# A change to a kernel

A Trainium2 kernel in raw Bass. Each change is traced through the code before it is run; then its result is given, and at the end why.

## The inputs

From the reference program:

~~~python
kernel_name = 'mk_vit_tower_cls_d2_tok_img512_r4_6ce8b3'
~~~

The reference program's inputs, by name, type and shape:

~~~text
x: float32 [64, 3, 224, 224]
cls_tok: float32 [1, 1, 128]
L0_tok_conv_w: float32 [768, 128]
L0_tok_conv_b: float32 [128]
L0_tok_cls_token: float32 [1, 1, 128]
L0_tok_pos_embed: float32 [1, 197, 128]
L0_tok_ln1_w: float32 [4, 128]
L0_tok_ln1_b: float32 [4, 128]
L0_tok_qkv_w: float32 [4, 128, 384]
L0_tok_qkv_b: float32 [4, 384]
L0_tok_proj_w: float32 [4, 128, 128]
L0_tok_proj_b: float32 [4, 128]
L0_tok_ln2_w: float32 [4, 128]
L0_tok_ln2_b: float32 [4, 128]
L0_tok_fc1_w: float32 [4, 128, 256]
L0_tok_fc1_b: float32 [4, 256]
L0_tok_fc2_w: float32 [4, 256, 128]
L0_tok_fc2_b: float32 [4, 128]
L0_tok_norm_w: float32 [128]
L0_tok_norm_b: float32 [128]
L0_attn_Wq: float32 [128, 128]
L0_attn_Wk: float32 [128, 128]
L0_attn_Wv: float32 [128, 128]
L0_ffn_Wg: float32 [128, 8]
L0_ffn_W1: float32 [8, 128, 512]
L0_ffn_b1: float32 [8, 512]
L0_ffn_W2: float32 [8, 512, 128]
L0_ffn_b2: float32 [8, 128]
L0_ffn_ln_g: float32 [128]
L0_ffn_ln_b: float32 [128]
L0_ffn_out_g: float32 [128]
L0_ffn_out_b: float32 [128]
L1_attn_basis: float32 [128, 128]
L1_attn_shared_q_w: float32 [128, 128]
L1_attn_shared_k_w: float32 [128, 128]
L1_attn_v_coeffs: float32 [128, 128]
L1_attn_o_coeffs: float32 [128, 128]
L1_attn_decay_logits: float32 [4]
L1_attn_out_scale: float32 []
L1_ffn_gate_w: float32 [128, 8]
L1_ffn_gate_b: float32 [8]
L1_ffn_w1: float32 [8, 128, 256]
L1_ffn_b1: float32 [8, 256]
L1_ffn_w2: float32 [8, 256, 128]
L1_ffn_b2: float32 [8, 128]
~~~

## The kernel

This version passes the check below. Parts that the changes do not touch are left out, as marked.

~~~python
from contextlib import ExitStack
from math import log, sqrt
# ... lines 3 to 9 stand in the diff
BATCH, CH, IMG, PATCH, D = 64, 3, 224, 16, 128
GRID = IMG // PATCH
DEPTH, HEADS, HD, MLP = 4, 8, 16, 256
TOK = GRID * GRID + 2
TT = TOK // 2
NB = 2
NG = 2
NC = NB * TOK
# ... lines 18 to 20 left out
E = 8
F0, F1 = 512 // D, 256 // D
HALF = PATCH // 2
XW = IMG - HALF
# ... lines 25 to 28 left out
RING = 6
LH = 4
# ... lines 31 to 41 left out
def constants():
# ... lines 43 to 53 left out
    c["mask_qk"] = np.stack([np.where(n > p + TT * t, -1e30, -n * lg * sqrt(D)) for t in range(2)], 1).astype(np.float32)
    c["mask_kq"] = np.stack([np.where(n < p + TT * t, -1e30, 0.0 * n) for t in range(2)], 1).astype(np.float32)
    c["key_decay"] = np.concatenate([-(p + TT * t) * lg for t in range(2)], 1).astype(np.float32)
# ... lines 57 to 67 stand in the diff
        after = add("act", "square", 0, WIDE_A, after)
    return add("dve", "scale", 0, WIDE_V, add("act", "rstd", 0, 0.99, add("pe", "stat", 0, LONG, after)))
def centered(add, after):
    after = add("act", "center_read", 0, 0.76, add("pe", "center", 0, LONG, after))
    return normalized(add, after, square=False)
def conv_ops(add, last, n):
    for b in range(NB):
        last = add("dve", "conv_h", b, 0.4, add("pe", "conv", b, 2.7, last))
    return last
def qkv_ops(add, last, n):
    prod = [add("pe", "qk", k, LONG, last) for k in range(4)]
    q = [add("act", "q_read", k, WIDE_A, prod[k]) for k in range(2)]
    vp = add("pe", "v", 0, 0.87, q[0])
# ... lines 81 to 92 stand in the diff
    return [add("dve", "q_shift", g, WIDE_V, rows) for g in range(2)][1]
def attn_ops(add, last, n):
# ... lines 95 to 101 stand in the diff
        if k == 4 * NB + 3:
            oread.append(add("act", "o_read", 0, READ_A, av[NB - 1]))
# ... lines 104 to 125 left out
    qb = [add("dve", "q_round", k, 0.27, q[k]) for k in range(2)]
# ... lines 127 to 149 left out
        st = add("pe", "st", i, 2 * SHORT, k, *d[i - 2:i - 1] if i >= 2 else [])
# ... lines 151 to 162 left out
    ring, hid, down, term = [], [], [], []
# ... lines 164 to 188 left out
def signals(kind, n):
# ... lines 190 to 200 stand in the diff
        "mlp": {"fc1_psum": 2, "hid": 2, "fc2_psum": 1, "h": 1},
        "tower_out": {"affine": 1, "h": 1},
        "retention": {"qk_psum": 2, "q": 2, "q_bf": 2, "v_psum": 1, "v": 1, "smax_psum": NB, "max": NB, "mt_hi": 1,
                      "mt": 1, "st_psum": NB, "exp": NB, "av_psum": 1, "sum_psum": 1, "log": 1, "rsum": 1,
                      "o_norm": 1, "h": 1},
        "linear": {"qk_psum": 2, "sq": 2, "stat_psum": 2, "floor": 2, "log": 2, "rstd": 2, "q": 1, "k": LH,
                   "v_psum": 1, "v": 1, "st_psum": LH * NB, "decayed": LH * NB, "av_psum": NB, "o": 1, "proj_psum": 1,
# ... lines 208 to 215 left out
    ops, at, last = [], {}, None
# ... lines 217 to 219 left out
        def add(engine, name, i, us, *follows):
            ops.append((engine, name, i, us, [f for f in follows if f is not None], kind, n, rnd, begins))
            return len(ops) - 1
        last = build(add)
        for name, k in signals(kind, n).items():
            at[name] = at.get(name, 0) + k
    for rnd in range(ROUNDS):
        step("conv", 0, rnd, lambda add: conv_ops(add, last, 0))
        for l in range(DEPTH):
            step("ln_h", l, rnd, lambda add: normalized(add, last))
            step("qkv", l, rnd, lambda add: qkv_ops(add, last, l))
# ... lines 231 to 261 left out
    free, table, order = {"pe": 0.0, "act": 0.0, "dve": 0.0}, None, []
# ... lines 263 to 277 left out
        start, g, e, need, _ = best
        i = queues[g][e].pop(0)
        free[e] = end[g][i] = start + ops[i][3]
# ... lines 281 to 284 left out
def tower_kernel(nc, x, conv_w, pos_t, vecs, w_qk, w_v, w_v_pad, w_p, w_fc1, w_fc2, w_ret, w_lin, coef, gates, gate_b,
                 decay_logits, m0_w1, m0_w2, m1_w1, m1_w2, consts, out):
    OPS, NAMES = stream()
    ORDER = merged(OPS)
    with ExitStack() as ctx:
        def sb(name, shape, dt=F32):
            return ctx.enter_context(nc.sbuf_tensor(name, shape, dt))
        def sem(name):
            return ctx.enter_context(nc.semaphore(name))
# ... lines 294 to 312 left out
        meanm = sb("meanm", [D, D])
        ones = sb("ones", [D, D])
# ... lines 315 to 317 left out
        mask_kq = sb("mask_kq", [TT, 2, TOK], BF16)
# ... lines 319 to 353 stand in the diff
            G.mt = sb(f"mt{t}", [TT, U, 2, D], BF16)
            G.lg = sb(f"lg{t}", [TT, 7, U, E])
            G.ix = sb(f"ix{t}", [TT, U, E], U32)
# ... lines 357 to 359 left out
            G.ps = ctx.enter_context(nc.psum_tensor(f"ps{t}", [D, 4, 512], F32))
            G.x_in = sem(f"x_in_{t}")
            G.s = {n: sem(f"{n}_{t}") for n in NAMES}
            G.out_done = sem(f"out_done_{t}")
# ... lines 364 to 376 left out
        st_pos = groups[1].arena[:, 1824:1824 + TOK]
# ... lines 378 to 385 left out
        with nc.Block() as block:
            @block.sync
            def _(sp):
# ... lines 389 to 392 left out
                for dst, src in ((vec[:, :], vecs), (wqk[:, :, :, :], w_qk), (wv[:, :, :], w_v), (st_wvp, w_v_pad),
# ... lines 394 to 397 left out
                                 (w2[1][:, :, :], m1_w2), (ident[:, :], consts["ident"]),
                                 (center[:, :], consts["center"]), (meanm[:, :], consts["mean"]),
                                 (ones[:, :], consts["ones"]), (headsum[:, :], consts["headsum"]),
# ... lines 401 to 407 stand in the diff
                sp.wait_ge(s_load, 16 * (n + 2))
                sp.wait_ge(groups[0].x_in, XWAIT)
# ... lines 410 to 416 stand in the diff
                pool.memset(eps[:, 0:1], EPS)
                pool.memset(eps[:, 1:2], 0.5 * log(LIFT)).then_inc(s_const, 1)
                pool.wait_ge(s_const, 1)
        with nc.Block() as block:
            @block.vector
            def _(dve):
                for G in groups:
                    dve.memset(G.va[:, :, :, HD:HD + 1], 1.0).then_inc(s_const, 1)
# ... lines 425 to 498 left out
                dve.tensor_tensor(v("qk_b", 0, n), v("qk_b", 0, n), psA[:, 0, 0:n], ALU.add)
# ... lines 500 to 541 left out
        def wait(eng, sem_, count):
            if count > 0:
                eng.wait_ge(sem_, count)
        def real(ap):
            return ap.rearrange("p (b n) -> p b n", b=NB)[:, :, 1:TOK]
        def bank(G, k):
            return G.ps[:, k, 0:NC]
        with nc.Fori(0, ITERS) as it:
            with nc.Block() as block:
                @block.tensor
                def _(pe):
                    for g, (engine, op, i, _, _, kind, n, rnd, counts) in ORDER:
# ... lines 554 to 559 left out
                        if op == "conv":
                            if rnd > 0 and i == 0:
                                pe.wait_ge(G.x_in, XWAIT * rnd)
                                pe.wait_ge(S["out_sb"], at["out_sb"])
                            for j in range(HALF):
                                mm = pe.matmul(G.ps[:, i, 0:GRID * GRID], cw[:, j, :],
                                               G.x[0:CK, i, :, j:j + PATCH * (GRID - 1) + 1:PATCH],
                                               start=(j == 0), stop=(j == HALF - 1))
# ... lines 568 to 574 stand in the diff
                        elif op == "qk":
                            w = wqk[:, n, i, :] if kind == "qkv" else wret[:, i, :] if kind == "retention" else wlin[:, i, :]
                            pe.wait_ge(S["z"], at["z"])
                            pe.matmul(bank(G, i), w, G.z[:, :], start=True, stop=True).then_inc(S["qk_psum"], 1)
                        elif op == "v":
# ... lines 580 to 584 left out
                            for u in range(U):
                                mm = pe.matmul(G.ps[0:TT, b, u * D:(u + 1) * D], G.z[:, u * TT:(u + 1) * TT], w,
# ... lines 587 to 604 stand in the diff
                            for grp in range(2):
                                for u in range(U):
                                    mm = pe.matmul(G.ps[:, grp, u * TT:(u + 1) * TT], G.mt[:, u, grp, :],
                                                   identb[0:TT, 0:TT], start=True, stop=True)
                                mm.then_inc(S["mrow_psum"], 1)
                        elif op == "st" and kind == "attn":
                            grp, rest = divmod(i, 4 * NB)
                            b, j = divmod(rest, 4)
                            pe.wait_ge(S["q_aug"], at["q_aug"])
# ... lines 614 to 622 stand in the diff
                            pe.wait_ge(S["v"], at["v"])
                            pe.wait_ge(S["exp"], at["exp"] + 4 * i + 4)
                            for kt in range(2):
# ... lines 626 to 632 stand in the diff
                            pe.wait_ge(S["o"], at["o"] + i + 1)
                            pe.matmul(bank(G, 2 + i), headsum[:, :], G.o[:, i, :], start=True, stop=True)\
                                .then_inc(S["sum_psum"], 1)
                        elif op == "proj" and kind == "attn":
                            pe.wait_ge(S["exp"], at["exp"] + HEADS * NB)
                            pe.wait_ge(S["o_norm"], at["o_norm"] + i + 1)
                            mm = pe.matmul(bank(G, 0), wp[:, n, i, :], G.o[:, i, :], start=(i == 0), stop=(i == 1))
                            if i == 1:
                                mm.then_inc(S["proj_psum"], 1)
# ... lines 642 to 645 left out
                        elif op == "fc2":
                            pe.wait_ge(S["hid"], at["hid"] + i + 1)
                            mm = pe.matmul(bank(G, 2), fc2[:, n, i, :], G.hid[:, i, :], start=(i == 0), stop=(i == 1))
# ... lines 649 to 659 left out
                        elif op == "st" and kind == "retention":
                            pe.wait_ge(S["v"], at["v"] + 1)
                            pe.wait_ge(S["mt"], at["mt"] + 1)
                            for kt in range(2):
# ... lines 664 to 667 left out
                                for qt in range(2):
                                    for part in range(2):
                                        mm = pe.matmul(o[:, qt * TT:(qt + 1) * TT],
                                                       G.mt[:, 2 * i + qt, 0, 16 + part:17 + part].to_broadcast([TT, TT]),
                                                       identb[0:TT, 0:TT], start=False, stop=(qt == 1 and part == 1))
                            mm.then_inc(S["st_psum"], 1)
                        elif op in ("av", "probsum") and kind == "retention":
                            pe.wait_ge(S["exp"], at["exp"] + NB)
                            for b in range(NB):
                                for kt in range(2):
                                    w = G.vr[:, 2 * b + kt, :] if op == "av" else ones[0:TT, :]
                                    mm = pe.matmul(G.ps[:, 0 if op == "av" else 1, b * TOK:(b + 1) * TOK], w,
                                                   G.p[0:TT, b, kt * TOK:(kt + 1) * TOK], start=(kt == 0), stop=(kt == 1))
                            mm.then_inc(S["av_psum" if op == "av" else "sum_psum"], 1)
                        elif op == "norm":
# ... lines 683 to 689 stand in the diff
                            pe.wait_ge(S["k"], at["k"] + LH)
                            if i >= 2:
                                pe.wait_ge(S["decayed"], at["decayed"] + i - 1)
                            for kt in range(2):
                                mm = pe.matmul(G.ps[0:TT, i % 2, kt * TOK:(kt + 1) * TOK],
                                               G.k[:, h, b * TOK + kt * TT:b * TOK + (kt + 1) * TT],
                                               G.q[:, 0, b * TOK:(b + 1) * TOK], start=True, stop=True)
                            mm.then_inc(S["st_psum"], 1)
                        elif op == "av" and kind == "linear":
                            pe.wait_ge(S["v"], at["v"] + 1)
                            pe.wait_ge(S["decayed"], at["decayed"] + LH * (i + 1))
                            for kt in range(2):
                                for j in range(LH):
                                    mm = pe.matmul(G.ps[32 * j:32 * j + 32, 2, i * TOK:(i + 1) * TOK],
# ... lines 704 to 743 left out
                        elif op == "out_turn":
                            pe.wait_ge(S["h"], at["h"] + 1)
                            for u in range(U):
                                mm = pe.transpose(G.ps[0:TT, 0, u * D:(u + 1) * D], G.h[:, u * TT:(u + 1) * TT], ident[:, :])
# ... lines 748 to 751 left out
                def _(act):
                    table = None
                    for g, (engine, op, i, _, _, kind, n, rnd, counts) in ORDER:
# ... lines 755 to 763 left out
                        if op == "square":
                            act.wait_ge(S["h"], at["h"])
                            wait(act, S["stat_psum"], at["stat_psum"])
                            if kind == "ln_z":
# ... lines 768 to 778 stand in the diff
                            act.wait_ge(S["log"], at["log"] + 1)
                            act.activation(bank(G, 0), bank(G, 0), ACT.Exp, scale=-0.5).then_inc(S["rstd"], 1)
                        elif op == "q_read":
                            act.wait_ge(S["qk_psum"], at["qk_psum"] + i + 1)
# ... lines 783 to 785 left out
                            else:
                                act.activation(G.q[:, i, :], bank(G, i), ACT.Copy).then_inc(S["q"], 1)
                        elif op == "k_read":
                            if n == 0 and i == 0:
# ... lines 790 to 796 stand in the diff
                            if kind == "qkv":
                                act.activation(G.va[:, :, :, 0:HD].rearrange("p u h d -> p (u h) d"),
                                               G.ps[0:TT, 0, 0:U * D].rearrange("p (uh d) -> p uh d", d=HD), ACT.Copy)\
                                    .then_inc(S["v"], 1)
                            else:
                                act.activation(G.vr[:, :, :], G.ps[0:TT, 2, 0:U * D].rearrange("p (u d) -> p u d", u=U),
                                               ACT.Copy).then_inc(S["v"], 1)
                        elif op == "exp" and kind == "attn":
# ... lines 805 to 811 stand in the diff
                            act.activation(G.o[:, i, :], bank(G, 2 + i), ACT.Copy).then_inc(S["o"], 1)
                        elif op == "rsum" and kind == "attn":
                            act.wait_ge(S["sum_psum"], at["sum_psum"] + i + 1)
                            act.activation(bank(G, 2 + i), bank(G, 2 + i), ACT.Ln).then_inc(S["log"], 1)
# ... lines 816 to 823 stand in the diff
                                    .then_inc(S["hid"], 1)
                        elif op == "exp" and kind == "retention":
                            act.wait_ge(S["st_psum"], at["st_psum"] + i + 1)
                            for kt in range(2):
                                ex = act.activation(G.p[0:TT, i, kt * TOK:(kt + 1) * TOK],
                                                    G.ps[0:TT, 2 + i, kt * TOK:(kt + 1) * TOK], ACT.Exp,
                                                    bias=key_decay[:, kt:kt + 1], scale=D ** -0.5)
                            ex.then_inc(S["exp"], 1)
                        elif op == "rsum" and kind == "retention":
# ... lines 833 to 843 stand in the diff
                            act.activation(t, t, ACT.Ln).then_inc(S["log"], 1)
                            act.wait_ge(S["log"], at["log"] + i + 1)
                            act.activation(t, t, ACT.Exp, bias=eps[:, 1:2], scale=-0.5).then_inc(S["rstd"], 1)
                        elif op == "o_read" and kind == "linear":
                            act.wait_ge(S["av_psum"], at["av_psum"] + NB)
                            act.activation(G.q[:, 1, :], bank(G, 2), ACT.Copy).then_inc(S["o"], 1)
                        elif op == "gap_exp":
                            act.wait_ge(S["gap"], at["gap"] + 1)
                            act.activation(G.sc[:, 1, :, 0], G.sc[:, 0, :, 0], ACT.Exp).then_inc(S["egap"], 1)
                        elif op in ("hid_tanh", "hid_relu"):
# ... lines 854 to 857 left out
                            act.activation(G.hid[:, i % 4, :], bank(G, r % 2),
                                           ACT.Gelu_apprx_tanh if n == 0 else ACT.Relu,
                                           bias=v("m0_b1" if n == 0 else "m1_b1", i)).then_inc(S["up_read"], 1)
                        elif op == "ct_read":
                            act.wait_ge(S["gateT_psum"], at["gateT_psum"] + 1)
                            act.activation(G.ct[:, :], bank(G, 3), ACT.Copy).then_inc(S["gateT"], 1)
                        elif op == "spread_read":
# ... lines 865 to 867 left out
                                act.wait_ge(S["term"], at["term"] + i - 1)
# ... lines 869 to 875 stand in the diff
                            act.activation(G.ob[:, :, :], G.ps[0:TT, 0, 0:U * D].rearrange("p (u d) -> p u d", u=U), ACT.Copy)\
                                .then_inc(S["out_sb"], 1)
                            act.wait_ge(S["out_sb"], rnd + 1)
                            first = (it * (NG * ROUNDS) + rnd * NG + g) * NB
                            act.dma_start(out[bass.ds(first, NB)].rearrange("b (t p) d -> p (b t) d", t=2), G.ob[:, :, :])\
                                .then_inc(G.out_done, 16)
# ... lines 882 to 884 left out
                def _(dve):
                    for g, (engine, op, i, _, _, kind, n, rnd, counts) in ORDER:
# ... lines 887 to 891 left out
                        if op == "conv_h":
# ... lines 893 to 897 left out
                            dve.wait_ge(S["conv_psum"], at["conv_psum"] + i + 1)
                            dve.tensor_tensor(hv[:, i, 2:TOK], G.ps[:, i, 0:GRID * GRID], posb[:, 2:TOK], ALU.add)\
                                .then_inc(S["h"], 1)
                        elif op == "scale":
# ... lines 902 to 904 left out
                            dve.tensor_tensor(dst[:, :], src[:, :], bank(G, 0), ALU.mult).then_inc(S["z"], 1)
# ... lines 906 to 915 stand in the diff
                            src = G.ps[0:TT, b0:b0 + NB, 0:2 * TOK].rearrange("p b (t n) -> p b t n", t=2)[:, :, :, 1:TOK]
                            dve.tensor_reduce(G.negm[:, i], src, X, ALU.max, negate=True).then_inc(S["max"], 1)
                        elif op == "max_parts":
                            if kind == "qkv":
                                dve.wait_ge(S["max"], at["max"] + HEADS)
# ... lines 921 to 927 left out
                            dve.wait_ge(S["mt_hi"], at["mt_hi"] + 1)
# ... lines 929 to 935 stand in the diff
                        elif op in ("proj_add", "fc2_add") and kind in ("attn", "mlp"):
                            made, src, bias = ("proj_psum", bank(G, 0), "proj_b") if kind == "attn" else \
                                ("fc2_psum", bank(G, 2), "fc2_b")
                            dve.wait_ge(S[made], at[made] + 1)
                            dve.scalar_tensor_tensor(out=real(G.h[:, :]), in0=real(src), scalar=v(bias, n),
                                                     in1=real(G.h[:, :]), op0=ALU.add, op1=ALU.add).then_inc(S["h"], 1)
                        elif op == "tower_out":
                            dve.wait_ge(S["z"], at["z"])
                            dve.tensor_scalar(G.h[:, :], G.z[:, :], v("norm_w"), v("norm_b"), ALU.mult, ALU.add)\
                                .then_inc(S["affine"], 1)
                            dve.wait_ge(S["affine"], at["affine"] + 1)
# ... lines 947 to 949 left out
                        elif op == "max" and kind == "retention":
                            dve.wait_ge(S["smax_psum"], at["smax_psum"] + i + 1)
                            dve.tensor_reduce(G.negm[:, 0, i], G.ps[0:TT, i, 0:2 * TOK].rearrange("p (t n) -> p t n", t=2),
                                              X, ALU.max, negate=True).then_inc(S["max"], 1)
# ... lines 954 to 960 stand in the diff
                            L, mx = G.lg[:, 0], G.lg[:, 1]
                            dve.wait_ge(S["gate_psum"], at["gate_psum"] + 1)
                            dve.tensor_tensor(L, G.ps[0:TT, 3, 0:U * E].rearrange("p (u e) -> p u e", u=U),
# ... lines 964 to 966 left out
                            for u in range(U):
                                dve.max(mx[:, u], L[:, u]).then_inc(S["top"], 1)
# ... lines 969 to 973 left out
                        elif op == "gates":
                            done = [0]
# ... lines 976 to 998 left out
                            dve.tensor_tensor(p3, r2, p2, ALU.subtract).then_inc(S["parts"], 1)
                        elif op == "term":
                            dve.wait_ge(S["down"], at["down"] + (i + 1) * ft)
# ... lines 1002 to 1019 stand in the diff
                                .then_inc(S["floor"], 1)
                        elif op == "q_scale":
                            dve.wait_ge(S["rstd"], at["rstd"] + 1)
                            dve.tensor_tensor(G.q[:, 0, :], bank(G, 0), G.p[:, 4, 0:NC], ALU.mult).then_inc(S["q"], 1)
                        elif op == "k_scale":
                            dve.wait_ge(S["rstd"], at["rstd"] + 2)
                            for h in range(LH):
                                r = slice(32 * h, 32 * h + 32)
                                dve.tensor_tensor(G.k[r, h, :], bank(G, 1)[r], G.p[r, 5, 0:NC], ALU.mult).then_inc(S["k"], 1)
                        elif op == "decay":
                            b, h = divmod(i, LH)
# ... lines 1031 to 1042 left out
                        elif op == "out_add":
                            dve.wait_ge(S["acc"], at["acc"])
                            dve.tensor_tensor(G.h[:, :], G.h[:, :], G.acc, ALU.add).then_inc(S["h"], 1)
                        else:
                            raise ValueError(op)
                @block.gpsimd
                def _(pool):
# ... lines 1050 to 1056 stand in the diff
                    for rnd in range(ROUNDS):
                        for g, G in enumerate(groups):
                            sp.wait_ge(G.s["h"], through[rnd])
                            load_images(sp, G, (it * (NG * ROUNDS) + (rnd + 1) * NG + g) % (BATCH // NB))
                    for G in groups:
                        sp.wait_ge(G.x_in, XWAIT * ROUNDS)
                        sp.wait_ge(G.out_done, 16 * ROUNDS)
            with nc.Block() as block:
                @block.gpsimd
                def _(pool):
                    for G in groups:
                        pool.sem_clear(range(G.x_in.num, G.out_done.num + 1))
def _layout(inputs):
# ... lines 1070 to 1083 stand in the diff
        "ln2_w": t["ln2_w"].T, "ln2_b": t["ln2_b"].T, "proj_b": t["proj_b"].T, "fc2_b": t["fc2_b"].T,
        "fc1_b": t["fc1_b"].reshape(DEPTH * 2, D).T, "qk_b": qk_b.reshape(DEPTH * 4, D).T,
# ... lines 1086 to 1089 left out
        "out_scale": np.broadcast_to(a["L1_attn_out_scale"].reshape(1), (D,)),
    }
# ... lines 1092 to 1098 stand in the diff
        "w_fc1": t["fc1_w"].transpose(1, 0, 2),
        "w_fc2": t["fc2_w"].reshape(DEPTH, 2, D, D).transpose(2, 0, 1, 3),
# ... lines 1101 to 1112 left out
def kernel(**inputs):
# ... lines 1114 to 1116 left out
    data, consts = _layout(inputs), constants()
# ... lines 1118 to 1125 left out
~~~

## The check

Each version is built for the chip and then run in the instruction-level simulator with its race detector on. The run must end, and the outputs must be finite and agree with the reference within bounds. A version can fail by a data race, a semaphore race, a deadlock, NaN or inf, wrong values, a read of memory that it has not written, or a refusal by the build. The simulator fills memory that was never written with NaN and refuses most reads of bytes that still belong to an earlier tile. The race detector takes semaphore waits and drains, with what follows from them, as order. Queue order serves between TensorE's matmuls and transposes, except in the row-tile case below; on another engine it does not order a compute instruction's write after an earlier compute instruction's read, whatever the distance. It also counts as data races, when nothing orders them, two engines on one PSUM bank and 32-partition quadrant, reads included; two matmuls from different row tiles of one tiling mode into one bank and quadrant; and two Pool instructions in which different Q7 cores both read or both write the same 16 partitions, the cores being counted from each operand's start partition. A wait on an engine's compute instruction covers its earlier compute instructions. Most reads of SBUF or PSUM bytes last written under another tensor's name are refused, padding included.

## Change 1, to the kernel above

~~~diff
--- before.py
+++ after.py
@@ -3,7 +3,7 @@
 import concourse.bass as bass
 import numpy as np
 from concourse import mybir
-F32, BF16, U32 = mybir.dt.float32, mybir.dt.bfloat16, mybir.dt.uint32
+F32, F32R, BF16, U32 = mybir.dt.float32, mybir.dt.float32r, mybir.dt.bfloat16, mybir.dt.uint32
 ALU = mybir.AluOpType
 ACT = mybir.ActivationFunctionType
 X = mybir.AxisListType.X
@@ -57,11 +57,13 @@
     diff = p - (np.arange(TW)[None, :] - TT)
     c["steps"] = np.maximum(diff - 1, 0).astype(np.float32)
     c["future"] = (diff > 0).astype(np.float32)
+    low = (np.arange(D) % 32 >= HD).astype(np.float32)
+    c["halves"] = np.stack([-low, 1 - low], 1)
     c["iota"] = np.broadcast_to(np.arange(E, dtype=np.float32), (TT, E)).copy()
     return c
 class Group:
     pass
-LONG, SHORT, LOW = 0.67, 0.34, 0.1
+LONG, SHORT, LOW = 0.67, 0.34, 0.09
 WIDE_A, READ_A, WIDE_V = 0.47, 0.38, 0.48
 def normalized(add, after, square=True):
     if square:
@@ -81,12 +83,12 @@
     k = [add("act", "k_read", h, WIDE_A, prod[2 + h // 4]) for h in range(4)]
     v = add("act", "v_read", 0, 0.48, vp)
     k += [add("act", "k_read", h, WIDE_A, prod[2 + h // 4]) for h in range(4, HEADS)]
-    qb = [add("dve", "q_round", i, 0.27, q[i]) for i in range(2)]
-    kb = [add("dve", "k_round", h, 0.27, k[h]) for h in range(HEADS)]
+    qb = [add("dve", "q_split", i, 0.95, q[i]) for i in range(2)]
+    low = [add("dve", "k_low", h, 0.54, k[h]) for h in range(HEADS)]
     ends, mx = [], []
     for h in range(HEADS):
-        free = [v] if h == 0 else [k[-1]] if h == 1 else [mx[h - 4 // NB]]
-        p = add("pe", "smax", h, 0.34, kb[h], qb[h // 4], *free)
+        free = [v] if h == 0 else [low[-1]] if h == 1 else [mx[h - 4 // NB]]
+        p = add("pe", "smax", h, 0.36, k[h], qb[h // 4], *free)
         mx.append(add("dve", "max", h, 0.88, p))
     mt = add("dve", "max_parts", 0, 0.31, mx[-1])
     rows = add("pe", "max_rows", 0, 0.35, mt)
@@ -95,7 +97,7 @@
     e, av, oread, dn = [], [], [], []
     K = HEADS * NB
     for k in range(K):
-        st = add("pe", "st", k, 2 * SHORT, last, *e[k - 2:k - 1] if k >= 2 else [])
+        st = add("pe", "st", k, 4 * LOW, last, *e[k - 2:k - 1] if k >= 2 else [])
         e.append(add("act", "exp", k, READ_A, st, *([av[(k - RING) // 4]] if k >= RING else [])))
         if k >= 5 and k % 4 == 1:
             av.append(add("pe", "av", (k - 5) // 4, 0.82, e[k - 2]))
@@ -190,11 +192,11 @@
     ln = {"sq": 1, "stat_psum": 1, "log": 1, "rstd": 1, "z": 1}
     ft = F0 if n == 0 else F1
     return {
-        "conv": {"conv_psum": NB, "h": NB + 1, "zeroed": 1},
+        "conv": {"conv_psum": NB, "h": NB + 1, "zeroed": 1 + HEADS},
         "ln_h": ln,
         "ln_z": ln,
         "ln_full": ln | {"cen_psum": 1, "cen": 1},
-        "qkv": {"qk_psum": 4, "q": 2, "q_bf": 2, "k": HEADS, "k_bf": HEADS, "v_psum": 1, "v": 1,
+        "qkv": {"qk_psum": 4, "q": 2, "q_high": 2, "q_parts": 2, "k": HEADS, "k_low": HEADS, "v_psum": 1, "v": 1,
                 "smax_psum": HEADS, "max": HEADS, "mt_hi": 1, "mt": 1, "mrow_psum": 2, "q_aug": 2},
         "attn": {"st_psum": HEADS * NB, "exp": HEADS * NB, "av_psum": 2 * NB, "o": 2, "sum_psum": 2, "log": 2,
                  "rsum": 2, "o_norm": 2, "proj_psum": 1, "h": 1},
@@ -319,35 +321,38 @@
         key_decay = sb("key_decay", [TT, 2])
         decay = sb("decay", [TT, LH, TW])
         iota = sb("iota", [TT, E])
+        halves = sb("halves", [D, 2])
         eps = sb("eps", [D, 2])
         row99 = sb("row99", [D, 16])
         def v(name, k=0, n=1):
             return vec[:, VEC[name][0] + k:VEC[name][0] + k + n]
-        KW, PW = HEADS * NC, RING * 2 * TOK
-        ARENA = KW + PW + 2 * NC
+        KW = HEADS * NC
         groups = []
         for g in range(NG):
             G = Group()
             groups.append(G)
             t = "AB"[g]
-            G.arena = sb(f"arena{t}", [D, ARENA])
+            place = -(-nc.sbuf_base // 32) * 32
+            keys = sb(f"keys{t}", [D, 2 * KW], F32R)
+            G.arena = nc.alloc_sbuf_tensor_at(f"arena{t}", [D, 2 * KW], F32, offset=place)
+            G.k_high, G.k_low = (keys[:, i * KW:(i + 1) * KW].rearrange("p (h n) -> p h n", h=HEADS) for i in range(2))
+            assert NB * GRID * XW <= 2 * KW
+            G.x = G.arena[:, 0:NB * GRID * XW].rearrange("p (b y w) -> p b y w", b=NB, y=GRID)
             G.k = G.arena[:, 0:KW].rearrange("p (h n) -> p h n", h=HEADS)
-            G.p = G.arena[:, KW:KW + PW].rearrange("p (s n) -> p s n", s=RING)
-            G.o = G.arena[:, KW + PW:ARENA].rearrange("p (g n) -> p g n", g=2)
-            assert NB * GRID * XW <= ARENA
-            G.x = G.arena[:, 0:NB * GRID * XW].rearrange("p (b y w) -> p b y w", b=NB, y=GRID)
-            G.k_bf = sb(f"k_bf{t}", [D, HEADS, NC], BF16)
+            G.p = G.arena[:, KW:2 * KW].rearrange("p (s n) -> p s n", s=HEADS)
+            G.q_parts = sb(f"q_parts{t}", [D, 4, NC], F32R)
             G.q = sb(f"q{t}", [D, 2, NC])
             G.cb = G.q
+            G.o = G.q
             G.q_bf = sb(f"q_bf{t}", [D, 2, NC], BF16)
             G.acc = G.q_bf[:, :, :].rearrange("p g n -> p (g n)").bitcast(F32)
             G.h = sb(f"h{t}", [D, NC])
             G.z = sb(f"z{t}", [D, NC])
-            G.u = sb(f"u{t}", [D, NC])
-            G.sq = sb(f"sq{t}", [D, NC])
             G.va = sb(f"va{t}", [TT, U, HEADS, 32])
-            G.hid = sb(f"hid{t}", [D, 4, NC])
-            hflat = G.hid[:, :, :].rearrange("p f n -> p (f n)")
+            work = sb(f"work{t}", [D, RING, NC])
+            G.ring = work
+            G.hid, G.u, G.sq = work[:, 0:4], work[:, 4], work[:, 5]
+            hflat = G.hid.rearrange("p f n -> p (f n)")
             G.vr = hflat[0:TT, 0:U * D].rearrange("p (u d) -> p u d", u=U)
             G.ob = hflat[0:TT, U * D:2 * U * D].rearrange("p (u d) -> p u d", u=U)
             G.negm = sb(f"negm{t}", [TT, HEADS, NB, 2])
@@ -401,7 +406,7 @@
                                  (st_expert, consts["expert"]), (st_mqk, consts["mask_qk"]),
                                  (st_mkq, consts["mask_kq"]), (key_decay[:, :], consts["key_decay"]),
                                  (st_steps, consts["steps"]), (st_future, consts["future"]),
-                                 (iota[:, :], consts["iota"]), (st_pos[:, 1:TOK], pos_t)):
+                                 (iota[:, :], consts["iota"]), (halves[:, :], consts["halves"]), (st_pos[:, 1:TOK], pos_t)):
                     sp.dma_start(dst, src).then_inc(s_load, 16)
                     n += 1
                 load_images(sp, groups[0], 0)
@@ -410,7 +415,6 @@
             @block.gpsimd
             def _(pool):
                 for G in groups:
-                    pool.memset(G.k_bf[:, :, :], 0.0)
                     pool.memset(G.va[:, :, :, :], 0.0)
                     pool.memset(G.mt[:, :, :, :], 0.0)
                     pool.memset(G.cc[:, :, :], 0.0)
@@ -568,7 +572,7 @@
                             mm.then_inc(S["conv_psum"], 1)
                         elif op == "stat":
                             pe.wait_ge(S["sq"], at["sq"] + 1)
-                            pe.matmul(bank(G, 0), meanm[:, :], G.sq[:, :], start=True, stop=True).then_inc(S["stat_psum"], 1)
+                            pe.matmul(bank(G, 0), meanm[:, :], G.sq, start=True, stop=True).then_inc(S["stat_psum"], 1)
                         elif op == "center":
                             pe.wait_ge(S["h"], at["h"])
                             pe.matmul(bank(G, 1), center[:, :], G.h[:, :], start=True, stop=True).then_inc(S["cen_psum"], 1)
@@ -587,18 +591,19 @@
                                                start=True, stop=True)
                             mm.then_inc(S["v_psum"], 1)
                         elif op == "smax" and kind == "qkv":
-                            pe.wait_ge(S["k_bf"], at["k_bf"] + i + 1)
-                            pe.wait_ge(S["q_bf"], at["q_bf"] + 1 + i // 4)
+                            pe.wait_ge(S["k"], at["k"] + i + 1)
+                            pe.wait_ge(S["q_parts"], at["q_parts"] + 1 + i // 4)
                             pe.wait_ge(S["v"], at["v"] + 1)
                             if (i + 1) * NB > 2:
                                 pe.wait_ge(S["k"], at["k"] + HEADS)
+                                pe.wait_ge(S["k_low"], at["k_low"] + HEADS)
                             if i * NB >= 4:
                                 pe.wait_ge(S["max"], at["max"] + i - 4 // NB + 1)
                             for b in range(NB):
                                 for qt in range(2):
                                     mm = pe.matmul(G.ps[0:TT, (i * NB + b) % 4, qt * TOK:(qt + 1) * TOK],
-                                                   G.q_bf[:, i // 4, b * TOK + qt * TT:b * TOK + (qt + 1) * TT],
-                                                   G.k_bf[:, i, b * TOK:(b + 1) * TOK], start=True, stop=True)
+                                                   G.q_parts[:, i // 4, b * TOK + qt * TT:b * TOK + (qt + 1) * TT],
+                                                   G.k_high[:, i, b * TOK:(b + 1) * TOK], start=True, stop=True)
                             mm.then_inc(S["smax_psum"], 1)
                         elif op == "max_rows":
                             pe.wait_ge(S["mt"], at["mt"] + 1)
@@ -614,9 +619,12 @@
                             if i >= 2:
                                 pe.wait_ge(S["exp"], at["exp"] + i - 1)
                             for kt in range(2):
-                                mm = pe.matmul(G.ps[0:TT, i % 2, kt * TOK:(kt + 1) * TOK],
-                                               G.k[:, 4 * grp + j, b * TOK + kt * TT:b * TOK + (kt + 1) * TT],
-                                               G.q[:, grp, b * TOK:(b + 1) * TOK], start=True, stop=True)
+                                o = G.ps[0:TT, i % 2, kt * TOK:(kt + 1) * TOK]
+                                keys_of = slice(b * TOK + kt * TT, b * TOK + (kt + 1) * TT)
+                                pe.matmul(o, G.k_high[:, 4 * grp + j, keys_of],
+                                          G.q_parts[:, grp, b * TOK:(b + 1) * TOK], start=True, stop=False)
+                                mm = pe.matmul(o, G.k_low[:, 4 * grp + j, keys_of],
+                                               G.q_parts[:, 2 + grp, b * TOK:(b + 1) * TOK], start=False, stop=True)
                             mm.then_inc(S["st_psum"], 1)
                         elif op == "av" and kind == "attn":
                             grp, b = divmod(i, NB)
@@ -626,7 +634,7 @@
                                 for j in range(4):
                                     mm = pe.matmul(G.ps[32 * j:32 * j + 32, 2 + grp, b * TOK:(b + 1) * TOK],
                                                    G.va[:, 2 * b + kt, 4 * grp + j, :],
-                                                   G.p[0:TT, (4 * i + j) % RING, kt * TOK:(kt + 1) * TOK],
+                                                   G.ring[0:TT, (4 * i + j) % RING, kt * TOK:(kt + 1) * TOK],
                                                    start=(kt == 0), stop=(kt == 1))
                             mm.then_inc(S["av_psum"], 1)
                         elif op == "headsum":
@@ -683,7 +691,7 @@
                             pe.wait_ge(S["sq"], at["sq"] + i + 1)
                             if i == 1:
                                 pe.wait_ge(S["floor"], at["floor"] + 1)
-                            pe.matmul(bank(G, 3), ones[:, :], G.sq[:, :], start=True, stop=True).then_inc(S["stat_psum"], 1)
+                            pe.matmul(bank(G, 3), ones[:, :], G.sq, start=True, stop=True).then_inc(S["stat_psum"], 1)
                         elif op == "st" and kind == "linear":
                             b, h = divmod(i, LH)
                             pe.wait_ge(S["q"], at["q"] + 1)
@@ -768,11 +776,11 @@
                                 act.wait_ge(S["z"], at["z"])
                             if kind == "moe0_out":
                                 act.wait_ge(S["s"], at["s"] + 1)
-                            act.activation(G.sq[:, :], (G.h if kind == "ln_h" else G.z)[:, :], ACT.Square).then_inc(S["sq"], 1)
+                            act.activation(G.sq, (G.h if kind == "ln_h" else G.z)[:, :], ACT.Square).then_inc(S["sq"], 1)
                         elif op == "center_read":
                             act.wait_ge(S["cen_psum"], at["cen_psum"] + 1)
-                            act.activation(G.u[:, :], bank(G, 1), ACT.Copy).then_inc(S["cen"], 1)
-                            act.activation(G.sq[:, :], bank(G, 1), ACT.Square).then_inc(S["sq"], 1)
+                            act.activation(G.u, bank(G, 1), ACT.Copy).then_inc(S["cen"], 1)
+                            act.activation(G.sq, bank(G, 1), ACT.Square).then_inc(S["sq"], 1)
                         elif op == "rstd":
                             act.wait_ge(S["stat_psum"], at["stat_psum"] + 1)
                             act.activation(bank(G, 0), bank(G, 0), ACT.Ln, bias=eps[:, 0:1]).then_inc(S["log"], 1)
@@ -790,7 +798,7 @@
                                 act.wait_ge(S["zeroed"], at["zeroed"])
                             r = slice(32 * (i % 4), 32 * (i % 4) + 32)
                             act.wait_ge(S["qk_psum"], at["qk_psum"] + 3 + i // 4)
-                            act.activation(real(G.k[r, i, :]), real(bank(G, 2 + i // 4)[r]), ACT.Identity,
+                            act.activation(real(G.k_high[r, i, :]), real(bank(G, 2 + i // 4)[r]), ACT.Identity,
                                            bias=v("qk_b", 4 * n + 2 + i // 4)[r]).then_inc(S["k"], 1)
                         elif op == "v_read":
                             act.wait_ge(S["v_psum"], at["v_psum"] + 1)
@@ -805,7 +813,9 @@
                             act.wait_ge(S["st_psum"], at["st_psum"] + i + 1)
                             if i >= RING:
                                 act.wait_ge(S["av_psum"], at["av_psum"] + (i - RING) // 4 + 1)
-                            act.activation(G.p[0:TT, i % RING, :], G.ps[0:TT, i % 2, 0:2 * TOK], ACT.Exp,
+                            if n == 0 and i == 1:
+                                wait(act, G.out_done, 16 * rnd)
+                            act.activation(G.ring[0:TT, i % RING, :], G.ps[0:TT, i % 2, 0:2 * TOK], ACT.Exp,
                                            scale=HD ** -0.5).then_inc(S["exp"], 1)
                         elif op == "o_read" and kind == "attn":
                             act.wait_ge(S["av_psum"], at["av_psum"] + NB * (i + 1))
@@ -816,8 +826,6 @@
                             act.wait_ge(S["log"], at["log"] + i + 1)
                             act.activation(bank(G, 2 + i), bank(G, 2 + i), ACT.Exp, scale=-1.0).then_inc(S["rsum"], 1)
                         elif op == "gelu":
-                            if n == 0:
-                                wait(act, G.out_done, 16 * rnd)
                             for f in range(2):
                                 act.wait_ge(S["fc1_psum"], at["fc1_psum"] + f + 1)
                                 act.activation(G.hid[:, f, :], bank(G, f), ACT.Gelu, bias=v("fc1_b", 2 * n + f))\
@@ -833,11 +841,11 @@
                             act.wait_ge(S["sum_psum"], at["sum_psum"] + 1)
                             act.activation(bank(G, 1), bank(G, 1), ACT.Ln).then_inc(S["log"], 1)
                             act.wait_ge(S["log"], at["log"] + 1)
-                            act.activation(G.sq[:, :], bank(G, 1), ACT.Exp, scale=-1.0).then_inc(S["rsum"], 1)
+                            act.activation(G.sq, bank(G, 1), ACT.Exp, scale=-1.0).then_inc(S["rsum"], 1)
                         elif op == "qk_square":
                             act.wait_ge(S["qk_psum"], at["qk_psum"] + i + 1)
                             act.wait_ge(S["stat_psum"], at["stat_psum"] + i)
-                            act.activation(G.sq[:, :], bank(G, i), ACT.Square).then_inc(S["sq"], 1)
+                            act.activation(G.sq, bank(G, i), ACT.Square).then_inc(S["sq"], 1)
                         elif op == "rnorm":
                             t = G.p[:, 4 + i, 0:NC]
                             act.wait_ge(S["floor"], at["floor"] + i + 1)
@@ -869,7 +877,7 @@
                             act.activation(G.cb[:, i % 2, :], bank(G, r % 2), ACT.Copy).then_inc(S["up_read"], 1)
                         elif op == "affine":
                             act.wait_ge(S["z"], at["z"] + 1)
-                            act.activation(G.sq[:, :], G.z[:, :], ACT.Identity, bias=v("out_b"), scale=v("out_g"))\
+                            act.activation(G.sq, G.z[:, :], ACT.Identity, bias=v("out_b"), scale=v("out_g"))\
                                 .then_inc(S["affine"], 1)
                         elif op == "out_read":
                             act.wait_ge(S["out_psum"], at["out_psum"] + 1)
@@ -906,10 +914,21 @@
                         elif op == "q_round":
                             dve.wait_ge(S["q"], at["q"] + i + 1)
                             dve.tensor_copy(G.q_bf[:, i, :], G.q[:, i, :]).then_inc(S["q_bf"], 1)
-                        elif op == "k_round":
-                            r = slice(32 * (i % 4), 32 * (i % 4) + 32)
+                        elif op == "q_split":
+                            high, both = G.q_parts[:, 2 + i, :], G.q_parts[:, i, :]
+                            dve.wait_ge(S["q"], at["q"] + i + 1)
+                            dve.tensor_copy(high, G.q[:, i, :]).then_inc(S["q_high"], 1)
+                            dve.wait_ge(S["q_high"], at["q_high"] + i + 1)
+                            dve.scalar_tensor_tensor(out=both, in0=high.bitcast(F32), scalar=halves[:, 0:1],
+                                                     in1=G.q[:, i, :], op0=ALU.mult, op1=ALU.add)\
+                                .then_inc(S["q_parts"], 1)
+                        elif op == "k_low":
+                            r = slice(32 * (i % 4), 32 * (i % 4) + HD)
                             dve.wait_ge(S["k"], at["k"] + i + 1)
-                            dve.tensor_copy(real(G.k_bf[r, i, :]), real(G.k[r, i, :])).then_inc(S["k_bf"], 1)
+                            dve.scalar_tensor_tensor(out=real(G.k_low[r, i, :]), in0=real(bank(G, 2 + i // 4)[r]),
+                                                     scalar=v("qk_b", 4 * n + 2 + i // 4)[r],
+                                                     in1=real(G.k_high[r, i, :]).bitcast(F32), op0=ALU.add,
+                                                     op1=ALU.subtract).then_inc(S["k_low"], 1)
                         elif op == "max" and kind == "qkv":
                             dve.wait_ge(S["smax_psum"], at["smax_psum"] + i + 1)
                             b0 = (i * NB) % 4
@@ -929,7 +948,8 @@
                             dve.tensor_tensor(lo, src, hi, ALU.subtract).then_inc(S["mt"], 1)
                         elif op == "q_shift":
                             dve.wait_ge(S["mrow_psum"], at["mrow_psum"] + i + 1)
-                            dve.tensor_tensor(G.q[:, i, :], G.q[:, i, :], bank(G, i), ALU.add).then_inc(S["q_aug"], 1)
+                            dve.scalar_tensor_tensor(out=G.q_parts[:, 2 + i, :], in0=G.q[:, i, :], scalar=halves[:, 1:2],
+                                                     in1=bank(G, i), op0=ALU.mult, op1=ALU.add).then_inc(S["q_aug"], 1)
                         elif op == "o_scale" and kind == "attn":
                             dve.wait_ge(S["rsum"], at["rsum"] + i + 1)
                             dve.tensor_tensor(G.o[:, i, :], G.o[:, i, :], bank(G, 2 + i), ALU.mult).then_inc(S["o_norm"], 1)
@@ -954,7 +974,7 @@
                         elif op == "o_scale" and kind == "retention":
                             dve.wait_ge(S["rsum"], at["rsum"] + 1)
                             dve.wait_ge(S["av_psum"], at["av_psum"] + 1)
-                            dve.tensor_tensor(G.z[:, :], bank(G, 0), G.sq[:, :], ALU.mult).then_inc(S["o_norm"], 1)
+                            dve.tensor_tensor(G.z[:, :], bank(G, 0), G.sq, ALU.mult).then_inc(S["o_norm"], 1)
                             dve.wait_ge(S["o_norm"], at["o_norm"] + 1)
                             dve.tensor_tensor(G.h[:, :], G.h[:, :], G.z[:, :], ALU.add).then_inc(S["h"], 1)
                         elif op == "top":
@@ -1002,18 +1022,18 @@
                             dve.wait_ge(S["up_read"], at["up_read"] + (i + 1) * (ft + 1))
                             if i > 1:
                                 dve.wait_ge(S["acc"], at["acc"] + i - 1)
-                            dve.scalar_tensor_tensor(out=G.acc if i == 0 else G.sq[:, :], in0=bank(G, 2 + i % 2),
+                            dve.scalar_tensor_tensor(out=G.acc if i == 0 else G.sq, in0=bank(G, 2 + i % 2),
                                                      scalar=v("m0_b2" if n == 0 else "m1_b2", i), in1=G.cb[:, i % 2, :],
                                                      op0=ALU.add, op1=ALU.mult).then_inc(S["term"], 1)
                         elif op == "acc":
                             dve.wait_ge(S["term"], at["term"] + i + 1)
-                            dve.tensor_tensor(G.acc, G.acc, G.sq[:, :], ALU.add).then_inc(S["acc"], 1)
+                            dve.tensor_tensor(G.acc, G.acc, G.sq, ALU.add).then_inc(S["acc"], 1)
                         elif op == "sum_z":
                             dve.wait_ge(S["acc"], at["acc"])
                             dve.tensor_tensor(G.z[:, :], G.z[:, :], G.acc, ALU.add).then_inc(S["s"], 1)
                         elif op == "out_add" and kind == "moe0_out":
                             dve.wait_ge(S["affine"], at["affine"] + 1)
-                            dve.tensor_tensor(G.h[:, :], G.h[:, :], G.sq[:, :], ALU.add).then_inc(S["h"], 1)
+                            dve.tensor_tensor(G.h[:, :], G.h[:, :], G.sq, ALU.add).then_inc(S["h"], 1)
                         elif op == "floor":
                             dve.wait_ge(S["stat_psum"], at["stat_psum"] + i + 1)
                             dve.tensor_scalar(G.p[:, 4 + i, 0:NC], bank(G, 3), TINY, LIFT, ALU.max, ALU.mult)\
@@ -1050,7 +1070,12 @@
                     for rnd in range(ROUNDS):
                         for G in groups:
                             pool.wait_ge(G.s["conv_psum"], NB * (rnd + 1))
-                            pool.memset(G.arena[:, 0:KW], 0.0).then_inc(G.s["zeroed"], 1)
+                            pool.memset(G.arena[:, :], 0.0).then_inc(G.s["zeroed"], 1)
+                            for h in range(HEADS):
+                                pool.wait_ge(G.s["zeroed"], (1 + HEADS) * rnd + 1 + h)
+                                r = slice(32 * (h % 4), 32 * (h % 4) + 32)
+                                pool.memset(real(G.p[r, h, :]), 1.0).then_inc(G.s["zeroed"], 1)
+                            pool.wait_ge(G.s["zeroed"], (1 + HEADS) * (rnd + 1))
                 @block.sync
                 def _(sp):
                     through = [counts["h"] for _, op, _, _, _, kind, n, _, counts in OPS if op == "gate" and n == 1]
@@ -1070,14 +1095,15 @@
     a = {k: np.asarray(v) for k, v in inputs.items()}
     t = {k[len("L0_tok_"):]: v for k, v in a.items() if k.startswith("L0_tok_")}
     f32 = np.float32
-    def pad_heads(w):
+    def pad_heads(w, twice=False):
         o = np.zeros((*w.shape[:-1], 2, 4, 32), f32)
         o[..., 0:HD] = w.reshape(*w.shape[:-1], 2, 4, HD)
+        if twice:
+            o[..., HD:] = o[..., 0:HD]
         return o.reshape(*w.shape[:-1], 2, D)
     qkv = t["qkv_w"].reshape(DEPTH, D, 3, D)
     qkv_b = t["qkv_b"].reshape(DEPTH, 3, D)
-    qk_b = pad_heads(qkv_b[:, 0:2])
-    qk_b.reshape(DEPTH, 2, 2, 4, 32)[:, 1, :, :, HD:HD + 2] = 1.0
+    qk_b = pad_heads(qkv_b[:, 0:2], twice=True)
     cols = {
         "conv_b": t["conv_b"], "cls_in": t["cls_token"].reshape(-1), "cls_out": a["cls_tok"].reshape(-1),
         "norm_w": t["norm_w"], "norm_b": t["norm_b"], "ln1_w": t["ln1_w"].T, "ln1_b": t["ln1_b"].T,
@@ -1092,7 +1118,7 @@
     vecs = np.concatenate([np.reshape(cols[n], (D, w)) for n, (_, w) in VEC.items()], 1)
     o = {
         "x": a["x"], "conv_w": t["conv_w"], "pos_t": t["pos_embed"][0].T, "vecs": vecs,
-        "w_qk": pad_heads(qkv[:, :, 0:2]).transpose(1, 0, 2, 3, 4).reshape(D, DEPTH, 4, D),
+        "w_qk": pad_heads(qkv[:, :, 0:2], twice=True).transpose(1, 0, 2, 3, 4).reshape(D, DEPTH, 4, D),
         "w_v": qkv[:, :, 2].transpose(1, 0, 2),
         "w_v_pad": pad_heads(qkv[:, :, 2]).transpose(1, 0, 2, 3),
         "w_p": pad_heads(t["proj_w"].transpose(0, 2, 1)).transpose(3, 0, 2, 1),
~~~

### Trace

1. Hunks in order.
 - F32R is imported.
 - The constant `halves` is added: column 0 is `-low`, column 1 is `1 - low`. `LOW` becomes 0.09.
 - Stream: `q_round`/`k_round` in qkv become `q_split`/`k_low`; smax follows `k[h]` and, at h == 1, `low[-1]`; the st estimate changes.
 - Counts: `zeroed` 1 becomes 9; `q_high`, `q_parts`, `k_low` are new; `k_bf` goes.
 - Allocation: `keys` (F32R) and `arena` (F32) share one place; `k_high`, `k_low`, `x`, `k`, `p`, `q_parts` are laid out; `o` aliases `q`; `work` holds ring, hid, u, sq.
 - Setup: load of `halves`; memset of `k_bf` removed.
 - PE: `sq` without slices; smax and st read `k_high`, `k_low`, `q_parts`; av reads `ring`.
 - ACT: `k_read` writes `k_high`; exp writes `ring` and takes over the `out_done` wait from gelu.
 - DVE: `q_split`, `k_low`, `q_shift`.
 - Pool: memset of the whole arena, then eight memsets to 1.0.
 - Host: `pad_heads(twice=True)` for q and k weights and biases.

2. Space. NC = 2·198 = 396 and KW = 8·396 = 3168. The old arena is 3168 + 2376 + 792 = 6336 floats; the new one is 2·3168 = 6336. `k_bf` (6336 bytes) leaves, and `q_parts` (4·396·4 = 6336 bytes) arrives. `work` is 6·396 floats, equal to hid + u + sq. Growth is `halves` plus alignment. It closes, provided that `alloc_sbuf_tensor_at` takes no room of its own; its code is not printed.

3. Do the two names really cover one range? `place = -(-nc.sbuf_base // 32) * 32` is read just before `keys` is allocated, and `arena` is put at `offset=place`. Both are [128, 6336] of 4 bytes. So `k_high` is byte for byte `G.k`, and `k_low` is `G.p`.

4. Arithmetic. `q_split` writes high = round(q) to `q_parts[2+i]`, then both = high·(-low) + q. Rows 0..15 of a strip get round(q); rows 16..31 get q - high, since the weights and bias now stand twice. `k_high` has k in all 32 rows, so the first matmul gives k_high·(q_high + q_low). `k_low` fills rows 0..15 with k - k_high, and rows 16..31 are meant to hold 1.0, which adds the max parts that `q_shift` put there: q·(1 - low) + bank keeps q in rows 0..15 and the max in the others. The values are right.

5. Does `k_low` collide with `k_read` in PSUM? For head i both read bank 2 + i//4, quadrant i%4, and each (bank, quadrant) pair belongs to one i. `dve.wait_ge(S["k"], at["k"] + i + 1)` puts DVE after ACT. smax 0 writes banks 0 and 1; smax 1 writes banks 2 and 3 only after `pe.wait_ge(S["k_low"], at["k_low"] + HEADS)`. No conflict.

6. Is `q_parts[2+i]` rewritten by `q_shift` under a reader? Its reader is the second op of `q_split`, whose `q_parts` increment is awaited by smax; max, the row transpose and `mrow_psum` follow, and `q_shift` waits for `mrow_psum`. Ordered. In the next layer the st reads come before exp, av, proj, h, z, qk and q.

7. `G.o = G.q`: `o_read` writes after `av_psum`, which follows exp, st and `q_aug`; `q_shift` was the last reader of q. Closed by that chain.

8. Ring over hid, u, sq. `ob` takes floats 512..1023 of `work` if U is 4. Slot 0 covers 0..395, slot 1 covers 396..791. So i = 1 is the first write over `ob`, and the `wait(act, G.out_done, 16 * rnd)` at n == 0, i == 1 meets it. The gelu wait it replaces came later in the same queue. Stat and scale reads of sq and u end before `z`, on which qk depends. Slot reuse at i = 6 waits for `av_psum` at least 1: av 0 reads slots 0..3. At i = 10 slot 4 waits for 2: av 1 reads 4, 5, 0, 1. Good.

9. Pool. The arena memset follows `conv_psum` at 2·(rnd+1), so x is read. For h = 0 the wait is 9·rnd + 1, for h = 7 it is 9·rnd + 8, and the closing one is 9·(rnd+1). Each memset waits for its predecessor, so the write-after-write pairs are ordered. `k_read` at n == 0, i == 0 waits for `at["zeroed"]` = 9·(rnd+1), and `k_low` comes after `k`. No deadlock: nothing Pool waits for depends on k.

10. Who writes the bytes that smax reads, and under which name? Group A, head 0, b = 0: the moving operand is `G.k_high[:, 0, 0:198]`, a view of `keysA`, all 128 partitions. `k_read` 0 writes `real(G.k_high[r, 0, :])` with r = 0..31 and columns 1..197 and 199..395. Partitions 32..127, and column 0 of every partition, are not written by it. Their last writer is `pool.memset(G.arena[:, :], 0.0)`, under the name `arenaA`. No printed line writes zeros through `keys`.

11. Could another instruction have written them under `keys`? `k_read` i touches only plane i, rows 32·(i%4) onward; `k_low` touches only the second half. In the setup blocks the printed lines write through `arena` (for example `st_pos`); the one earlier zeroing of keys, the `k_bf` memset, is removed. Lines 389 to 397 are partly left out, but the Pool memset runs after them in every round and overwrites all 6336 columns, so nothing there can help.

12. The check as stated refuses most reads of bytes last written under another tensor's name, padding included. The smax read is such a read: 96 partitions and one column. The first st reads it again in `k_high` and also in `k_low`, where rows 16..31 of that head's own strip hold the 1.0 written through `G.p`, an `arena` view. It does not depend on schedule.

13. The reverse direction. Linear reads `G.k[:, h, ...]` for h < 4: rows 32h..32h+31 are written by `k_scale` over columns 0:NC through `arena`, and the other rows still carry the arena memset, since `k_read` h wrote only those same rows. `G.p` slots of retention and linear are written as `arena` before the printed reads. The fault lies only on the `keys` side.

14. Operand rules. float32r into matmul has an odd stationary width of 99; the Trainium skill does not say that this is barred. `halves[:, 0:1]` is an F32 pointer scalar, and `k_low` has one PSUM input, which keeps the skill's PSUM page limit of one tensor input from PSUM per VectorE instruction. SBUF operands of `k_low` start in one quadrant. Whether the builder demands that float32r inputs come from float32r writers cannot be seen.

15. Weighing. Semaphores, banks, ring and arithmetic hold. The certain fault is step 10, met at the first smax of group A in the first round. A build refusal of the overlap or of float32r would come sooner but is only possible. Forecast: the simulator should refuse the read of `keys` bytes that still belong to `arena`.

Verdict before the run: it reads memory that it has not written, or goes out of bounds (chance of passing: 22 in 100).

### Result

The version read memory that it had not written, or went out of bounds.

~~~text
RuntimeError: Attempt to read data for sbuf tensor keysA (id: 39) accessed memory that's potentially conflicting with
  - arenaA_49 (line 337, 
~~~

## Trying a fix

Steps 10 to 12 found it: `keysA` is `G.k_high`, `arenaA_49` the Pool fill; the message is cut after line 337. The fill must be rewritten as `keys`. Linear then needs zeros as `arena` around its four key strips, so `k_scale` must supply them.

~~~diff
--- before.py
+++ after.py
@@ -193,5 +193,5 @@
     ft = F0 if n == 0 else F1
     return {
-        "conv": {"conv_psum": NB, "h": NB + 1, "zeroed": 1 + HEADS},
+        "conv": {"conv_psum": NB, "h": NB + 1, "zeroed": 2 + HEADS},
         "ln_h": ln,
         "ln_z": ln,
@@ -206,5 +206,5 @@
                       "mt": 1, "st_psum": NB, "exp": NB, "av_psum": 1, "sum_psum": 1, "log": 1, "rsum": 1,
                       "o_norm": 1, "h": 1},
-        "linear": {"qk_psum": 2, "sq": 2, "stat_psum": 2, "floor": 2, "log": 2, "rstd": 2, "q": 1, "k": LH,
+        "linear": {"qk_psum": 2, "sq": 2, "stat_psum": 2, "floor": 2, "log": 2, "rstd": 2, "q": 1, "k": LH + 1,
                    "v_psum": 1, "v": 1, "st_psum": LH * NB, "decayed": LH * NB, "av_psum": NB, "o": 1, "proj_psum": 1,
                    "h": 1},
@@ -335,4 +335,5 @@
             place = -(-nc.sbuf_base // 32) * 32
             keys = sb(f"keys{t}", [D, 2 * KW], F32R)
+            G.keys = keys
             G.arena = nc.alloc_sbuf_tensor_at(f"arena{t}", [D, 2 * KW], F32, offset=place)
             G.k_high, G.k_low = (keys[:, i * KW:(i + 1) * KW].rearrange("p (h n) -> p h n", h=HEADS) for i in range(2))
@@ -696,5 +697,5 @@
                             b, h = divmod(i, LH)
                             pe.wait_ge(S["q"], at["q"] + 1)
-                            pe.wait_ge(S["k"], at["k"] + LH)
+                            pe.wait_ge(S["k"], at["k"] + LH + 1)
                             if i >= 2:
                                 pe.wait_ge(S["decayed"], at["decayed"] + i - 1)
@@ -1044,4 +1045,6 @@
                         elif op == "k_scale":
                             dve.wait_ge(S["rstd"], at["rstd"] + 2)
+                            dve.memset(G.k[:, 0:LH, :], 0.0).then_inc(S["k"], 1)
+                            dve.wait_ge(S["k"], at["k"] + 1)
                             for h in range(LH):
                                 r = slice(32 * h, 32 * h + 32)
@@ -1073,8 +1076,10 @@
                             pool.memset(G.arena[:, :], 0.0).then_inc(G.s["zeroed"], 1)
                             for h in range(HEADS):
-                                pool.wait_ge(G.s["zeroed"], (1 + HEADS) * rnd + 1 + h)
+                                pool.wait_ge(G.s["zeroed"], (2 + HEADS) * rnd + 1 + h)
                                 r = slice(32 * (h % 4), 32 * (h % 4) + 32)
                                 pool.memset(real(G.p[r, h, :]), 1.0).then_inc(G.s["zeroed"], 1)
-                            pool.wait_ge(G.s["zeroed"], (1 + HEADS) * (rnd + 1))
+                            pool.wait_ge(G.s["zeroed"], (2 + HEADS) * rnd + 1 + HEADS)
+                            pool.tensor_copy(G.keys[:, :], G.arena[:, :]).then_inc(G.s["zeroed"], 1)
+                            pool.wait_ge(G.s["zeroed"], (2 + HEADS) * (rnd + 1))
                 @block.sync
                 def _(sp):
~~~

The in-place copy reads the fill as `arena` and writes it as `keys`; 0.0 and 1.0 survive rounding. `zeroed` rises to 10 per round, and `k_read` waits for all. Linear clears planes 0 to 3 as `arena`, with `k` rising to 5. No space is added. The main risks are a refusal of the float32r Pool copy or of two names in one instruction, and a left-out read of `arena` bytes that now belong to `keys`. Chance of passing: 66 in 100.

The patched version passed the check.

The pass confirms the patch as a whole: the rewrite as `keys` and the linear clearing were not tested apart, nor run on a chip. The copy writes the same values over themselves. By the printed lines, the clearing in `k_scale` touches only bytes that already hold zero or that `k_scale` then writes. So the patch only quiets the check. With it, `k_read` 0 of layer 0 waits for one more Pool instruction, and DVE clears inside `k_scale`. "`k_scale` must supply them" is too strong: any ordered write of those zeros through `arena` between the last attn st and linear's first would serve, as long as it does not erase what `k_scale` wrote.

## Why change 1 failed

Rule, from the check's text: most reads of bytes last written under another tensor's name are refused, padding included.

In the passing kernel smax read `k_bf`, zeroed by `pool.memset(G.k_bf[:, :, :], 0.0)` under its own name, and st read `G.k`, zeroed through `arena`.

For smax and st the patch only changes the writer's name: the same bits land in the same bytes, and the order was already there through `zeroed` and `k`. So only the checker objects; a chip has no tensor names (inferred, not run).

The trace in hindsight. The forecast was right, and step 10 decided it. Recounted: 3168 and 6336 columns, 6336 bytes each for `k_bf` and `q_parts`, `ob` at 512 to 1023, the `zeroed` waits 9·rnd + 1 to 9·rnd + 8, ring slots, banks 0 to 3. These hold. One reason in step 9 is too broad: "nothing Pool waits for depends on k" is not true across rounds, since from the second round conv waits for `out_sb` of the round before, which depends on that round's k. Its conclusion stands, because a group's k in a round needs only that group's `zeroed` up to that same round, which Pool raises before it waits for the next group's `conv_psum`, so the waits form no cycle.

Step 2 guessed at the allocator, step 3 at the exact overlay, step 8 at U, step 11 leaned on left-out lines, and step 14 left float32r open. The first result settles that the build took the space, the overlay and float32r, and that the two names overlap. Steps 4 to 9 are not proved by that run; the patched version's pass supports them.

To carry over. When a change lays two tensor names over one range of memory, take each read's full partition and column extent, padding included, and see that the last write to each of those bytes was made under the name that the read uses. This check refuses most reads for which that last write, a fill included, went through the other name.
